# A change to a kernel

A Trainium2 kernel in raw Bass. Each change is traced through the code before it is run; then its result is given, and at the end why.

## The inputs

From the reference program:

~~~python
kernel_name = 'mk_xattn_ffn_d1_seqx_r2_2a6144'
~~~

The reference program's inputs, by name, type and shape:

~~~text
x: float32 [1, 4096, 512]
ctx_1024: float32 [1, 3202, 512]
L0_xattn_Wk: float32 [512, 512]
L0_xattn_Wv: float32 [512, 512]
L0_xattn_bv: float32 [512]
L0_xattn_Wq: float32 [512, 512]
L0_xattn_bq: float32 [512]
L0_xattn_Wo: float32 [512, 512]
L0_xattn_bo: float32 [512]
L0_ffn_w_router: float32 [512, 16]
L0_ffn_w_fc: float32 [16, 512, 256]
L0_ffn_w_gate: float32 [16, 512, 256]
L0_ffn_w_proj: float32 [16, 256, 512]
~~~

## The kernel

This version passes the check below. Parts that the changes do not touch are left out, as marked.

~~~python
from contextlib import ExitStack
import concourse.bass as bass
from concourse import mybir
ALU = mybir.AluOpType
ACT = mybir.ActivationFunctionType
AX_X = mybir.AxisListType.X
F32, F16, BF16, I32 = mybir.dt.float32, mybir.dt.float16, mybir.dt.bfloat16, mybir.dt.int32
P = 128
EPS = 1e-5
XN_S = 2.0 ** 10
W_S = 2.0 ** 10
CTX_S = 2.0 ** 7
PR_LN = 15
H_S = 2.0 ** 4
OV_S = 2.0 ** 10
LAST_S = 2.0 ** 2
LN2 = 0.6931471805599453
def three_passes(pe, out, stationary, moving, first, last):
    s_hi, s_lo = stationary
    m_hi, m_lo = moving
    pe.matmul(out, s_hi, m_hi, start=first, stop=False)
    pe.matmul(out, s_hi, m_lo, start=False, stop=False)
    return pe.matmul(out, s_lo, m_hi, start=False, stop=last)
def build(nc, x, ctx_in, Wk, Wv, bv, Wq, bq, Wo, bo, w_router, w_fc, w_gate, w_proj, out):
    _, T, D = x.shape
    S = ctx_in.shape[1]
    E, _, H = w_fc.shape
    KT = D // P
    NT = T // P
    G4 = 4
    NK = S // P
    TAIL = S - NK * P
    CAP = 2 * T // E
    SM = float(D) ** -0.5
    assert D == 512 and 0 < TAIL <= 2 and CAP == 512 and NK % G4 == 1 and H == 2 * P
    x_t = x.rearrange("a (n p) d -> (a n) p d", p=P)
    ctx2 = ctx_in.rearrange("a s d -> (a s) d")
    out_t = out.rearrange("a (n p) d -> (a n) p d", p=P)
    Y_PAD = T
    Y_LAST = T + CAP
    y_dram = nc.dram_tensor("y_dram", [T + CAP + E, D], F32, kind="Internal").ap()
    rows_dram = nc.dram_tensor("rows_dram", [T, 2 * D], F16, kind="Internal").ap()
    blocks_q = nc.dram_tensor("blocks_q", [P, 2 * D], F16, kind="Internal").ap()
    blocks_r = nc.dram_tensor("blocks_r", [P, 2 * D], F16, kind="Internal").ap()
    TW = 8
    tbl_dram = nc.dram_tensor("tbl_dram", [2 * E * CAP, TW], F32, kind="Internal").ap()
    with ExitStack() as whole:
        def sem(name):
            return whole.enter_context(nc.semaphore(name))
        def sb(name, shape, dt, ctx=whole):
            return ctx.enter_context(nc.sbuf_tensor(name, shape, dt))
# ... lines 52 to 56 left out
        PP = sb("PP", [P, NT, 2], F32)
# ... lines 58 to 67 left out
        with ExitStack() as attn:
            S_PAD = -(-S // 16) * 16
# ... lines 70 to 82 left out
def setup(nc, v):
# ... lines 84 to 91 left out
    NC = NK // G4
    assert NK == G4 * NC + 1
    with ExitStack() as c:
# ... lines 95 to 125 left out
        NB = 6
        bank = [c.enter_context(nc.psum_tensor(f"bank{i}", [P, 512], F32)) for i in range(NB)]
        turn = [c.enter_context(nc.psum_tensor(f"turn{i}", [P, 2 * D], F16)) for i in range(2)]
# ... lines 129 to 134 left out
        def item_bank(i):
            return bank[(i + 3) % NB]
# ... lines 137 to 140 left out
        def turned_to(kind, n):
            if kind == "x":
                return (qt, xrT)[n][:]
            return cT[:, (n // G4) % 2, :, (n % G4) * P:(n % G4 + 1) * P]
        def in_group(n):
            return range(G4 * n, min(G4 * (n + 1), NK))
# ... lines 147 to 162 left out
        with nc.Block() as block:
            @block.sync
            def _(sp):
                def load_w(w, W, done):
                    sp.dma_start(w[:], W.rearrange("(k p) d -> p k d", p=P)).then_inc(done, 16)
                def load_c(n):
                    sp.dma_start(c_raw[:, n % G4, :], ctx2[n * P:(n + 1) * P, :]).then_inc(s_c[n % G4], 16)
# ... lines 170 to 212 left out
            def _(act):
# ... lines 214 to 217 left out
                def ctx_high(n):
                    act.wait_ge(s_c[n % G4], 16 * (n // G4 + 2))
                    if n >= 2:
                        act.wait_ge(t_pe, job["c", n - 2] + 1)
                    act.activation(c16[:, n % 2, 0:D], c_raw[:, n % G4, :], ACT.Copy, scale=CTX_S).then_inc(c_hi, 1)
                def query_high(t):
                    if t:
                        act.wait_ge(t_pe, job["x", 0] + 1)
                    act.wait_ge(xs_ready, t + 1)
                    act.activation(q16[:, 0:D], xqs[:], ACT.Copy, scale=XN_S).then_inc(x_hi, 1)
                def item_high(n, kind, j, cols=512):
                    i = at[n, kind, j]
                    act.wait_ge(i_pe, i + 1)
                    out = kT[:, j, 512 * n:512 * n + cols] if kind == "k" else vv[:, G4 * n + j, 0, :]
                    act.activation(out, item_bank(i)[:, 0:cols], ACT.Copy, scale=1.0 / W_S).then_inc(i_hi, 1)
                def turned(kind, n):
                    i = job[kind, n]
                    if i % 2:
                        return
                    act.wait_ge(t_pe, i + 1)
                    act.activation(turned_to(kind, n), turn[0][:].rearrange("p (q c) -> p q c", c=P),
                                   ACT.Copy).then_inc(t_act, 1)
# ... lines 240 to 265 left out
                for n in range(NC):
                    late = None
                    for k in range(G4):
                        if G4 * (n + 1) + k < NK:
                            ctx_high(G4 * (n + 1) + k)
                        item_high(n, "k", k)
                        if late is not None:
                            turned("c", late)
                        late = G4 * (n + 1) + k if G4 * (n + 1) + k < NK else None
                        if k == 2 and n in x_after:
                            query_high(x_after[n])
                    item_high(n, "v", 0)
                    if late is not None:
                        turned("c", late)
                    for j in range(1, G4):
                        item_high(n, "v", j)
                        if j == 2 and n in x_after:
                            turned("x", x_after[n])
                for k in range(KT):
# ... lines 285 to 289 left out
            def _(dve):
                def ctx_low(n):
                    dve.wait_ge(c_hi, n + 1)
                    dve.scalar_tensor_tensor(out=c16[:, n % 2, D:2 * D], in0=c_raw[:, n % G4, :], scalar=CTX_S,
                                             in1=c16[:, n % 2, 0:D], op0=ALU.mult, op1=ALU.subtract).then_inc(c_lo, 1)
                def item_low(n, kind, j, cols=512):
                    i = at[n, kind, j]
                    dve.wait_ge(i_hi, i + 1)
                    high, low = (kT[:, h * KT + j, 512 * n:512 * n + cols] if kind == "k" else vv[:, G4 * n + j, h, :]
                                 for h in range(2))
                    dve.scalar_tensor_tensor(out=low, in0=item_bank(i)[:, 0:cols], scalar=1.0 / W_S, in1=high,
                                             op0=ALU.mult, op1=ALU.subtract).then_inc(i_lo, 1)
                def turned(kind, n):
                    i = job[kind, n]
                    if i % 2 == 0:
                        return
                    dve.wait_ge(t_pe, i + 1)
                    dve.tensor_copy(turned_to(kind, n), turn[1][:].rearrange("p (q c) -> p q c", c=P)).then_inc(t_dve, 1)
# ... lines 308 to 338 left out
                def query(t, k):
                    if k == 0:
                        dve.wait_ge(s_x, 16 * (t + 1))
                        dve.bn_stats(st6[:], xq[:])
                        dve.drain()
                        dve.bn_aggr(mv[:], st6[:])
                        dve.drain()
                        dve.tensor_scalar(var_e[:], mv[:, 1:2], EPS, None, ALU.add).then_inc(ve_ready, 1)
                    if k == 1:
                        dve.wait_ge(rstd_ready, t + 1)
                        dve.tensor_scalar(shift[:], mv[:, 0:1], rstd[:], 1.0, ALU.mult, ALU.subtract)
                        dve.drain()
                        dve.tensor_scalar(xqs[:], xq[:], rstd[:], shift[:], ALU.mult, ALU.subtract).then_inc(xs_ready, 1)
                    if k == 3:
                        dve.wait_ge(x_hi, t + 1)
                        dve.scalar_tensor_tensor(out=q16[:, D:2 * D], in0=xqs[:], scalar=XN_S, in1=q16[:, 0:D],
                                                 op0=ALU.mult, op1=ALU.subtract).then_inc(x_lo, 1)
# ... lines 356 to 369 left out
                for n in range(NC):
                    late = None
                    for k in range(G4):
                        if G4 * (n + 1) + k < NK:
                            ctx_low(G4 * (n + 1) + k)
                        item_low(n, "k", k)
                        if late is not None:
                            turned("c", late)
                        late = G4 * (n + 1) + k if G4 * (n + 1) + k < NK else None
                        if n in x_after:
                            query(x_after[n], k)
                    item_low(n, "v", 0)
                    if late is not None:
                        turned("c", late)
                    for j in range(1, G4):
                        item_low(n, "v", j)
                        if j == 2 and n in x_after:
                            turned("x", x_after[n])
                for k in range(KT):
# ... lines 389 to 391 left out
            def _(pe):
                def own_bank(i):
                    wait_for(pe, i_lo, i - NB + 1)
                    if i == 3:
                        pe.wait_ge(bo_done, 1)
                    elif 4 <= i < 4 + TAIL:
                        pe.wait_ge(vt_out, i - 3)
                def keys(n, k, cols=512):
                    i = at[n, "k", k]
                    own_bank(i)
                    for t in range(KT):
                        if n == 0 and k == 0:
                            pe.wait_ge(w_lo, KT + t + 1)
                        last = three_passes(pe, item_bank(i)[:, 0:cols],
                                            (m_w[:, t, 0, k * P:(k + 1) * P], m_w[:, t, 1, k * P:(k + 1) * P]),
                                            (cT[:, n % 2, t, 0:cols], cT[:, n % 2, KT + t, 0:cols]), t == 0, t == KT - 1)
                    last.then_inc(i_pe, 1)
                def values(n, j):
                    i = at[n, "v", j]
                    own_bank(i)
                    for t in range(KT):
                        last = three_passes(pe, item_bank(i)[:],
                                            (cT[:, n % 2, t, j * P:(j + 1) * P], cT[:, n % 2, KT + t, j * P:(j + 1) * P]),
                                            (g_w[:, t, 0, :], g_w[:, t, 1, :]), t == 0, t == KT - 1)
                    last.then_inc(i_pe, 1)
                def turns(kind, n):
                    i = job[kind, n]
                    if kind == "c":
                        pe.wait_ge(c_lo, n + 1)
                    else:
                        pe.wait_ge(x_lo, n + 1)
                    wait_for(pe, (t_act, t_dve)[i % 2], i // 2)
                    rows = c16[:, n % 2] if kind == "c" else q16[:]
                    for q in range(2 * KT):
                        last = pe.transpose(turn[i % 2][:, q * P:(q + 1) * P], rows[:, q * P:(q + 1) * P], ident16[:])
                    last.then_inc(t_pe, 1)
                def group_in(n):
                    for i in (max(job["c", m] for m in in_group(n)),):
                        pe.wait_ge(t_act, i // 2 + 1)
                        wait_for(pe, t_dve, (i + 1) // 2)
# ... lines 432 to 481 left out
                for n in range(NC):
# ... lines 483 to 487 left out
                    for j in range(G4):
                        values(n, j)
                        if j == 1 and n in x_after:
                            turns("x", x_after[n])
                group_in(NC)
# ... lines 493 to 496 left out
def wait_for(engine, semaphore, n):
    if not isinstance(n, int) or n > 0:
        engine.wait_ge(semaphore, n)
def attend(nc, v):
# ... lines 501 to 504 left out
    D, S, KT, NT, NK, TAIL, E, CAP, SM = (v[n] for n in ("D", "S", "KT", "NT", "NK", "TAIL", "E", "CAP", "SM"))
# ... lines 506 to 511 left out
    CH = 4
    NCH = -(-NK // CH)
    chunk = [(CH * c, min(CH * (c + 1), NK)) for c in range(NCH)]
    groups = ((0, 2 * CH), (2 * CH, 4 * CH), (4 * CH, NK))
    NG = len(groups)
    SKIP = float(1 << 20)
    BL = 32
    NB = P // BL
    assert TAIL == 2
    def group_of(tile):
        return [a <= tile < b for a, b in groups].index(True)
    with ExitStack() as c_:
        def buf(name, shape, dt):
            return sb(name, shape, dt, c_)
# ... lines 526 to 571 left out
        before = buf("before", [P, P], BF16)
# ... lines 573 to 585 left out
        sc = [c_.enter_context(nc.psum_tensor(f"sc{i}", [P, 512], F32)) for i in range(3)]
        acc = c_.enter_context(nc.psum_tensor("acc", [P, 512], F32))
        ps_m = c_.enter_context(nc.psum_tensor("ps_m", [P, 512], F32))
        ps_x = c_.enter_context(nc.psum_tensor("ps_x", [P, 512], F32))
        ps_y = c_.enter_context(nc.psum_tensor("ps_y", [P, 512], F32))
        turn = c_.enter_context(nc.psum_tensor("turn", [P, 2 * KT, P], F16))
# ... lines 592 to 629 left out
        with nc.Block() as block:
            @block.sync
            def _(sp):
                def load_xq(t):
                    wait_for(sp, q_xs, t - 2)
                    sp.dma_start(xq[:], x_t[bass.ds(t, 1)].rearrange("a p c -> p (a c)")).then_inc(q_ld, 16)
                def load_x(t):
                    sp.dma_start(x_in[:], x_t[bass.ds(t, 1)].rearrange("a p c -> p (a c)")).then_inc(x_ld, 16)
                def store_x1(t):
                    sp.wait_ge(x1_rdy, t + 1)
                    sp.dma_start(y_dram[bass.ds(P * t, P), :], x1[:]).then_inc(x1_out, 16)
                def store_rows(t):
                    sp.wait_ge(xs_lo, t + 1)
                    sp.dma_start(rows_dram[bass.ds(P * t, P), :], row16[:]).then_inc(r_out, 16)
                def blocks_in(dest, blocks, done):
                    for i in range(NB):
                        sp.dma_start(dest[BL * i:BL * (i + 1)].rearrange("d k (g c) -> d k g c", c=BL),
                                     blocks.rearrange("(g d) (k i c) -> i d k g c", d=BL, i=NB, c=BL)[i]).then_inc(done, 16)
                def turn_query(t):
                    sp.wait_ge(qb_rdy, t - 1)
                    sp.dma_start(blocks_q, q_bl[:]).then_inc(qb_out, 16)
                    sp.wait_ge(qb_out, 16 * (t - 1))
                    blocks_in(qt, blocks_q, q_in)
# ... lines 653 to 657 left out
                sp.dma_start(raw_p[:], w_proj[0].rearrange("(k p) d -> p k d", p=P)).then_inc(wp_in, 16)
                def step(t, post, more_x, more_q, turn_q):
                    if post:
                        store_x1(t - 1)
                        store_rows(t - 1)
                    if more_q:
                        load_xq(t + 3)
                    if turn_q:
                        turn_query(t + 2)
                    if more_x:
                        sp.wait_ge(xb_rdy, t + 1)
                        load_x(t + 1)
# ... lines 670 to 682 left out
            def _(pool):
# ... lines 684 to 700 left out
                def add_bias(t):
                    pool.wait_ge(x_ld, 16 * (t + 1))
                    wait_for(pool, x1_rdy, t)
                    pool.tensor_tensor(xb[:], x_in[:], bo_row[:], ALU.add)
                    for i in range(TAIL):
                        pool.drain()
                        pool.wait_ge(vr_rdy, TAIL * t + i + 1)
                        added = pool.tensor_tensor(xb[:], xb[:], v_rel[:, i, :], ALU.add)
                    added.then_inc(xb_rdy, 1)
                def deviation(t):
                    pool.wait_ge(mv_rdy, t + 1)
                    pool.tensor_tensor(rstd[:], var_e[:], nhalf[:], ALU.pow).then_inc(rs_rdy, 1)
# ... lines 713 to 725 left out
                def deviation_q(t):
                    pool.wait_ge(q_var, t - 1)
                    pool.tensor_tensor(rstd_q[:], var_q[:], nhalf[:], ALU.pow)
                    pool.drain()
                    pool.tensor_tensor(mr_q[:], mv_q[:, 0:1], rstd_q[:], ALU.mult)
                    pool.drain()
                    pool.tensor_tensor(shift_q[:], ones_f[:, 0:1], mr_q[:], ALU.subtract).then_inc(q_rstd, 1)
                def sums(t, h):
                    for c in range(1, NCH):
                        a, b = chunk[c]
                        pool.wait_ge(ex_rdy, NG * t + group_of(a) + 1)
                        before_it = s_T[h][:, 0:CH, :] if c == 1 else sum4[:, 0:b - a, :]
                        pool.tensor_tensor(sum4[:, 0:b - a, :], before_it, s_T[h][:, a:b, :], ALU.add)
                        pool.drain()
                    pool.tensor_tensor(sum4[:, 0:2, :], sum4[:, 0:2, :], sum4[:, 2:4, :], ALU.add)
                    pool.drain()
                    wait_for(pool, rs_pe, t)
                    pool.tensor_tensor(sum1[:], sum4[:, 0, :], sum4[:, 1, :], ALU.add).then_inc(sum_rdy, 1)
                def step(t, h, post, more, more_q, placed=True):
                    if post:
                        deviation(t - 1)
                    if more_q:
                        deviation_q(t + 2)
                    if post and placed:
                        scatter(t - 2)
                    add_bias(t)
                    if more:
                        sums(t + 1, 1 - h)
# ... lines 754 to 766 left out
            def _(act):
                def copied(t, h, c):
                    a, b = chunk[c]
                    act.wait_ge(sc_pe, NCH * t + c + 1)
                    if not isinstance(t, int) or t > 1:
                        act.wait_ge(p_lo, NG * (t - 2) + group_of(a) + 1)
                        act.wait_ge(sum_rdy, t - 1)
                    act.activation(s_T[h][:, a:b, :].rearrange("p k c -> p (k c)"), sc[c % 3][:, 0:(b - a) * P],
                                   ACT.Copy).then_inc(sc_cp, 1)
                def tail_exp(t):
                    act.wait_ge(st_rdy, t + 1)
                    wait_for(act, rinv_rdy, t)
                    act.activation(p_tail[:], s_tail[:], ACT.Exp, bias=e_bias[:], scale=SM / (XN_S * CTX_S)).then_inc(pt_rdy, 1)
                def exponentials(t, h, g):
                    a, b = groups[g]
                    act.wait_ge(sub_rdy, NG * t + g + 1)
                    act.activation(s_T[h][:, a:b, :], s_T[h][:, a:b, :], ACT.Exp, bias=e_bias[:],
                                   scale=SM / (XN_S * CTX_S)).then_inc(ex_rdy, 1)
                def high(t, h, g):
                    a, b = groups[g]
                    act.wait_ge(ex_rdy, NG * t + g + 1)
                    if not isinstance(t, int) or t > 1:
                        act.wait_ge(pv_part, NG * (t - 2) + g + 1)
                    act.activation(pT[h][:, 0, a:b, :], s_T[h][:, a:b, :], ACT.Copy).then_inc(p_hi, 1)
                def rows_high(t):
                    act.wait_ge(mv_rdy, t + 1)
                    wait_for(act, r_pe, t)
                    act.activation(xs2[:], x1[:], ACT.Identity, bias=neg_mean[:]).then_inc(xs_rdy, 1)
                    act.wait_ge(xs_rdy, t + 1)
                    act.wait_ge(rs_rdy, t + 1)
                    wait_for(act, r_out, 16 * t)
                    act.activation(row16[:, 0:D], xs2[:], ACT.Copy, scale=rstd[:]).then_inc(xs_hi, 1)
                def tail_values(t):
                    act.wait_ge(rinv_rdy, t + 1)
                    wait_for(act, xb_rdy, t)
                    for i in range(TAIL):
                        act.activation(v_rel[:, i, :], v_tail[:, i, :], ACT.Copy, scale=p_rel[:, i:i + 1]).then_inc(vr_rdy, 1)
                def rows_turned(t):
                    act.wait_ge(r_pe, t + 1)
                    wait_for(act, lg_pe, t)
                    act.activation(xrT[:], turn[:], ACT.Copy).then_inc(r_in, 1)
                def router_sum(t):
                    act.wait_ge(oh_rdy, t + 1)
                    act.activation(rex[:], lg[:], ACT.Exp, bias=negm[:],
                                   accum_out=s_exp[:])
                    act.activation(e_two[:], m12[:, 1:2], ACT.Exp, bias=negm[:]).then_inc(rx_done, 1)
                def query_high(t):
                    act.wait_ge(q_rstd, t - 1)
                    wait_for(act, qb_rdy, t - 2)
                    act.activation(xqs[:], xq[:], ACT.Identity, bias=shift_q[:], scale=rstd_q[:]).then_inc(q_xs, 1)
                    act.wait_ge(q_xs, t - 1)
                    act.activation(q16[:, 0:D], xqs[:], ACT.Copy, scale=XN_S).then_inc(q_hi, 1)
                def step(t, h, post, more, more_q, copies=True, placed=True):
                    for c in range(NCH if more and copies else 0):
                        copied(t + 1, 1 - h, c)
                        if c == 3 and post and placed:
                            router_sum(t - 2)
                        if c == 2 and post:
                            rows_high(t - 1)
                        if c == 4 and more_q:
                            query_high(t + 2)
                    if post and not more:
                        router_sum(t - 2)
                        rows_high(t - 1)
                        tail_values(t)
                    if more:
                        tail_values(t)
                    if post:
                        rows_turned(t - 1)
                    if more:
                        tail_exp(t + 1)
                        exponentials(t + 1, 1 - h, 0)
                        exponentials(t + 1, 1 - h, 1)
                        high(t + 1, 1 - h, 0)
                    if more:
                        exponentials(t + 1, 1 - h, 2)
                        high(t + 1, 1 - h, 1)
                    if post and not more:
                        router_sum(t - 1)
                    if more:
                        high(t + 1, 1 - h, 2)
                act.wait_ge(a_wr, 16)
                act.activation(w_r16[:, :, 0, :], w_r[:], ACT.Copy, scale=W_S).then_inc(wr_hi, 1)
                act.wait_ge(a_const, 13)
                for c in range(NCH):
                    copied(0, 0, c)
                for c in range(3):
                    copied(1, 1, c)
                tail_exp(0)
                exponentials(0, 0, 0)
                copied(1, 1, 3)
                high(0, 0, 0)
                exponentials(0, 0, 1)
                copied(1, 1, 4)
                high(0, 0, 1)
                exponentials(0, 0, 2)
                copied(1, 1, 5)
                high(0, 0, 2)
                copied(1, 1, 6)
                query_high(2)
                step(0, 0, False, True, True, False)
                step(1, 1, True, True, True, placed=False)
                with act.Fori(1, NT // 2 - 1) as m:
                    for h in range(2):
                        step(2 * m + h, h, True, True, True)
                step(NT - 2, 0, True, True, False)
                step(NT - 1, 1, True, False, False)
                rows_high(NT - 1)
                rows_turned(NT - 1)
                router_sum(NT - 1)
                act.wait_ge(rx_done, NT)
            @block.vector
            def _(dve):
                def maximum(t, h, c):
                    a, b = chunk[c]
                    if c:
                        dve.drain()
                        dve.wait_ge(sc_cp, NCH * t + c + 1)
                        so_far = s_T[h][:, 0:CH, :] if c == 1 else rm[:, 0:b - a, :]
                        dve.tensor_tensor(rm[:, 0:b - a, :], so_far, s_T[h][:, a:b, :], ALU.max)
                def complete(t):
                    dve.drain()
                    dve.tensor_tensor(rm[:, 0:2, :], rm[:, 0:2, :], rm[:, 2:4, :], ALU.max)
                    dve.drain()
                    dve.tensor_tensor(rm1[:], rm[:, 0, :], rm[:, 1, :], ALU.max).then_inc(rm_rdy, 1)
                def shift(t, h):
                    dve.wait_ge(mx_pe, t + 1)
                    dve.reduce_max(mx[:], ps_x[:, 0:P + TAIL], AX_X)
                    dve.drain()
                    dve.tensor_scalar(diag[:], ident[:], mx[:], None, ALU.mult).then_inc(dg_rdy, 1)
                    wait_for(dve, pt_rdy, t)
                    dve.tensor_scalar(s_tail[:], ps_x[:, P:P + TAIL], mx[:], None, ALU.subtract).then_inc(st_rdy, 1)
                    dve.wait_ge(mb_pe, t + 1)
                    dve.tensor_copy(m_b[:], ps_y[:, 0:P]).then_inc(mb_rdy, 1)
                    dve.drain()
                    for g, (a, b) in enumerate(groups):
                        dve.tensor_tensor(s_T[h][:, a:b, :], s_T[h][:, a:b, :], m_b[:].unsqueeze(1).to_broadcast([P, b - a, P]),
                                          ALU.subtract).then_inc(sub_rdy, 1)
                def low(t, h, g):
                    a, b = groups[g]
                    dve.wait_ge(p_hi, NG * t + g + 1)
                    dve.tensor_tensor(pT[h][:, 1, a:b, :], s_T[h][:, a:b, :], pT[h][:, 0, a:b, :], ALU.subtract).then_inc(p_lo, 1)
                def inverse(t):
                    dve.wait_ge(pt_rdy, t + 1)
                    dve.tensor_tensor(rs_v[:], p_tail[:, 0:1], p_tail[:, 1:2], ALU.add)
                    dve.drain()
                    dve.wait_ge(rs_pe, t + 1)
                    dve.tensor_tensor(rs_v[:], ps_y[:, P:P + 1], rs_v[:], ALU.add)
                    dve.drain()
                    dve.tensor_scalar(rs_v[:], rs_v[:], CTX_S, None, ALU.mult)
                    dve.drain()
                    dve.reciprocal(rinv[:], rs_v[:])
                    dve.drain()
                    wait_for(dve, vr_rdy, TAIL * t)
                    dve.tensor_scalar(p_rel[:], p_tail[:], rinv[:], None, ALU.mult).then_inc(rinv_rdy, 1)
                def residual(t):
                    dve.wait_ge(pv_part, NG * (t + 1))
                    dve.wait_ge(xb_rdy, t + 1)
                    wait_for(dve, x1_out, 16 * t)
# ... lines 926 to 935 left out
                def rows_low(t):
                    dve.wait_ge(xs_hi, t + 1)
                    dve.scalar_tensor_tensor(out=row16[:, D:2 * D], in0=xs2[:], scalar=rstd[:], in1=row16[:, 0:D],
                                             op0=ALU.mult, op1=ALU.subtract).then_inc(xs_lo, 1)
                def query_blocks(t):
                    dve.transpose(q_bl[:], q16[:]).then_inc(qb_rdy, 1)
                def choose(k, logits):
                    dve.reduce_max(m12[:, k:k + 1], logits[:], AX_X)
                    dve.drain()
                    dve.scalar_tensor_tensor(out=hit[:], in0=logits[:], scalar=m12[:, k:k + 1], in1=rev[:],
                                             op0=ALU.is_equal, op1=ALU.mult)
                    dve.drain()
                    dve.reduce_max(r12[:, k:k + 1], hit[:], AX_X)
                    dve.drain()
                    return dve.tensor_scalar(oh[:, k, :], rev[:], r12[:, k:k + 1], None, ALU.is_equal)
# ... lines 951 to 987 left out
                def query(t, c):
                    if c == 3:
                        wait_for(dve, q_xs, t - 2)
                        dve.wait_ge(q_ld, 16 * (t - 1))
                        dve.bn_stats(st_q[:], xq[:])
                        dve.drain()
                        dve.bn_aggr(mv_q[:], st_q[:])
                        dve.drain()
                        dve.tensor_scalar(var_q[:], mv_q[:, 1:2], EPS, None, ALU.add).then_inc(q_var, 1)
                    if c == 5:
                        dve.wait_ge(q_hi, t - 1)
                        dve.scalar_tensor_tensor(out=q16[:, D:2 * D], in0=xqs[:], scalar=XN_S, in1=q16[:, 0:D],
                                                 op0=ALU.mult, op1=ALU.subtract).then_inc(q_lo, 1)
                def step(t, h, post, more, more_q, placed=True):
                    if post:
                        residual(t - 1)
                    for c in range(NCH if more else 0):
                        maximum(t + 1, 1 - h, c)
                        if c == 0 and post and placed:
                            route(t - 2)
                        if c == 5 and post and placed:
                            place(t - 2)
                        if c == 2 and post:
                                rows_low(t - 1)
                        if more_q:
                            query(t + 2, c)
                    if not more:
                        route(t - 2)
                        place(t - 2)
                        rows_low(t - 1)
                    if more:
                        complete(t + 1)
                    inverse(t)
                    if more_q:
                        query_blocks(t + 2)
                    if more:
                        shift(t + 1, 1 - h)
                    if not more:
                        route(t - 1)
                    for g in range(NG if more else 0):
                        low(t + 1, 1 - h, g)
                dve.wait_ge(wr_hi, 1)
                dve.scalar_tensor_tensor(out=w_r16[:, :, 1, :], in0=w_r[:], scalar=W_S, in1=w_r16[:, :, 0, :],
                                         op0=ALU.mult, op1=ALU.subtract).then_inc(wr_lo, 1)
                dve.wait_ge(a_const, 13)
                for c in range(NCH):
                    maximum(0, 0, c)
                complete(0)
                shift(0, 0)
                for c in range(NCH):
                    maximum(1, 1, c)
                    query(2, c)
                    if c > 3:
                        low(0, 0, c - 4)
                complete(1)
                inverse(0)
                query_blocks(2)
                shift(1, 1)
                for g in range(NG):
                    low(1, 1, g)
                step(1, 1, True, True, True, False)
                with dve.Fori(1, NT // 2 - 1) as m:
                    for h in range(2):
                        step(2 * m + h, h, True, True, True)
                step(NT - 2, 0, True, True, False)
                step(NT - 1, 1, True, False, False)
                place(NT - 2)
                residual(NT - 1)
                rows_low(NT - 1)
                route(NT - 1)
                place(NT - 1)
                dve.wait_ge(tot_pe, 1)
                dve.tensor_copy(tot1[:], ps_y[:, 0:E])
            @block.tensor
            def _(pe):
                def query_of(t):
                    return xrT if isinstance(t, int) and t == 1 else qt
                def scores(t, c):
                    a, b = chunk[c]
                    q_t = query_of(t)
                    if c == 0 and (not isinstance(t, int) or t > 1):
                        pe.wait_ge(q_in, 16 * NB * (t - 1))
                    wait_for(pe, sc_cp, NCH * t + c - 2)
                    for n in range(a, b):
                        for k in range(KT):
                            keys_high, keys_low = (kT[:, h * KT + k, n * P:(n + 1) * P] for h in range(2))
                            last = three_passes(pe, sc[c % 3][:, (n - a) * P:(n - a + 1) * P], (keys_high, keys_low),
                                                (q_t[:, k, :], q_t[:, KT + k, :]), k == 0, k == KT - 1)
                    last.then_inc(sc_pe, 1)
                def tail_scores(t):
                    q_t = query_of(t)
                    wait_for(pe, st_rdy, t)
                    for k in range(KT):
                        three_passes(pe, ps_x[:, P:P + TAIL], (q_t[:, k, :], q_t[:, KT + k, :]),
                                     (kT[:, k, NK * P:S], kT[:, KT + k, NK * P:S]), k == 0, k == KT - 1)
                def greatest(t):
                    pe.wait_ge(rm_rdy, t + 1)
                    pe.transpose(ps_x[:, 0:P], rm1[:], ident[:]).then_inc(mx_pe, 1)
                def spread(t):
                    pe.wait_ge(dg_rdy, t + 1)
                    wait_for(pe, rinv_rdy, t)
                    pe.matmul(ps_y[:, 0:P], ones_f[:], diag[:], start=True, stop=True).then_inc(mb_pe, 1)
                def row_sum(t):
                    pe.wait_ge(sum_rdy, t + 1)
                    pe.wait_ge(mb_rdy, t + 1)
                    pe.matmul(ps_y[:, P:P + 1], sum1[:], ones_f[:, 0:1], start=True, stop=True).then_inc(rs_pe, 1)
                def rows_T(t):
                    pe.wait_ge(xs_lo, t + 1)
                    wait_for(pe, r_in, t)
                    for k in range(2 * KT):
                        last = pe.transpose(turn[:, k, :], row16[:, k * P:(k + 1) * P], ident16[:])
                    last.then_inc(r_pe, 1)
                def times_values(t, h, post, more):
                    wait_for(pe, x1_rdy, t)
                    ends = [b - 1 for a, b in groups]
                    for k in range(NK):
                        for g, (a, b) in enumerate(groups):
                            if k == a:
                                pe.wait_ge(p_lo, NG * t + g + 1)
                        last = three_passes(pe, acc[:], (pT[h][:, 0, k, :], pT[h][:, 1, k, :]),
                                            (vv[:, k, 0, :], vv[:, k, 1, :]), k == 0, k == NK - 1)
                        if k in ends:
                            last.then_inc(pv_part, 1)
                        if k == 0:
                            row_sum(t)
                        if more and k == 8:
                            greatest(t + 1)
                        if more and k == 11:
                            spread(t + 1)
                        if post and k == (2 if more else 8):
                            rows_T(t - 1)
                        if post and k == 16:
                            logits(t - 1)
                        if post and not more and k == NK - 1:
                            places(t - 1)
                def logits(t):
                    pe.wait_ge(r_in, t + 1)
                    wait_for(pe, idx_rdy, t)
                    for k in range(KT):
                        pe.matmul(ps_m[:, 0:2 * E], xrT[:, k, :], w_r16[:, k].rearrange("p h e -> p (h e)"),
                                  start=(k == 0), stop=False)
                    for k in range(KT):
                        last = pe.matmul(ps_m[:, 0:E], xrT[:, KT + k, :], w_r16[:, k, 0, :],
                                         start=False, stop=(k == KT - 1))
                    last.then_inc(lg_pe, 1)
                def places(t):
                    pe.wait_ge(oh_rdy, t + 1)
                    pe.matmul(ps_m[:, 0:2 * E], before[:], oh[:].rearrange("p k e -> p (k e)"), start=True, stop=False)
                    pe.matmul(ps_m[:, 0:2 * E], ones_b[:], acc_oh[:].rearrange("p k e -> p (k e)"),
                              start=False, stop=True).then_inc(pos_pe, 1)
                def step(t, h, post, more, placed=True):
                    for c in range(NCH if more else 0):
                        scores(t + 1, c)
                        if c == 4 and placed:
                            places(t - 2)
                    if more:
                        tail_scores(t + 1)
                    else:
                        places(t - 2)
                    times_values(t, h, post, more)
                pe.wait_ge(a_const, 13)
                for c in range(NCH):
                    scores(0, c)
                tail_scores(0)
                pe.wait_ge(sc_cp, NCH)
                for c in range(NCH):
                    scores(1, c)
                    if c == 1:
                        greatest(0)
                    if c == 2:
                        spread(0)
                tail_scores(1)
                pe.wait_ge(wr_lo, 1)
                times_values(0, 0, False, True)
                step(1, 1, True, True, False)
                with pe.Fori(1, NT // 2 - 1) as m:
                    for h in range(2):
                        step(2 * m + h, h, True, True)
                step(NT - 2, 0, True, True)
                step(NT - 1, 1, True, False)
                rows_T(NT - 1)
                logits(NT - 1)
                places(NT - 1)
                pe.wait_ge(idx_rdy, NT)
                pe.matmul(ps_y[:, 0:E], ones_b[:], acc_oh[:, 0, :], start=True, stop=True).then_inc(tot_pe, 1)
def experts(nc, v):
    sb, sem = v["sb"], v["sem"]
    w_fc, w_gate, w_proj, out_t = (v[n] for n in ("w_fc", "w_gate", "w_proj", "out_t"))
    y_dram, rows_dram, Y_PAD, Y_LAST = (v[n] for n in ("y_dram", "rows_dram", "Y_PAD", "Y_LAST"))
    tbl_dram, TW, T, ident, ident16 = v["tbl_dram"], v["TW"], v["T"], v["ident"], v["ident16"]
    D, KT, NT, E, CAP, H = (v[n] for n in ("D", "KT", "NT", "E", "CAP", "H"))
    raw_g, raw_f, raw_p, wg_in, wf_in, wp_in = (v[n] for n in ("raw_g", "raw_f", "raw_p", "wg_in", "wf_in", "wp_in"))
    R12, PP, P12, OH2, tot1 = (v[n] for n in ("R12", "PP", "P12", "OH2", "tot1"))
    J = CAP // P
    HT = H // P
    PER = 2
    Q = 32
    assert E <= Q
    NY = NT // PER
    with ExitStack() as c_:
        def buf(name, shape, dt):
            return sb(name, shape, dt, c_)
        y_sb = buf("y_sb", [P, NT, D], F32)
        last_o = buf("last_o", [3 * Q, D], F32)
        last_h = buf("last_h", [3 * Q, D], F16)
        last_3 = buf("last_3", [3 * Q, D], F16)
        w_ov = buf("w_ov", [P, NT, E], F32)
        w_two = buf("w_two", [P, NT, E], F32)
        w_3 = buf("w_3", [P, NT, 3 * Q], F16)
        wT = buf("wT", [3 * Q, NT, P], F16)
        rev_e = buf("rev_e", [P, E], F32)
        ov = buf("ov", [P, NT, 2], F32)
        t1m = buf("t1m", [P, E], F32)
        tsel = buf("tsel", [P, NT], F32)
        rr = buf("rr", [P, E, J], F32)
        e_row = buf("e_row", [P, E, J], F32)
        cmp = buf("cmp", [P, E, J], F32)
        up_t = buf("up_t", [P, E * J], F32)
# ... lines 1206 to 1224 left out
        pg = [c_.enter_context(nc.psum_tensor(f"pg{i}", [P, 512], F32)) for i in range(4)]
        po = [c_.enter_context(nc.psum_tensor(f"po{i}", [P, 512], F32)) for i in range(2)]
        tp = [c_.enter_context(nc.psum_tensor(f"tp{i}", [P, 2 * KT * P], F16)) for i in range(2)]
# ... lines 1228 to 1254 left out
        with nc.Block() as block:
            @block.sync
            def _(sp):
                def load_gf(e):
                    sp.dma_start(raw_g[:], w_gate[bass.ds(e, 1)].rearrange("a (k p) h -> p (a k) h", p=P)).then_inc(wg_in, 16)
                    sp.dma_start(raw_f[:], w_fc[bass.ds(e, 1)].rearrange("a (k p) h -> p (a k) h", p=P)).then_inc(wf_in, 16)
                def load_p(e):
                    sp.dma_start(raw_p[:], w_proj[bass.ds(e, 1)].rearrange("a (k p) d -> p (a k) d", p=P)).then_inc(wp_in, 16)
# ... lines 1263 to 1265 left out
                def step(m, b, more_gf, more_p):
                    e = 2 * m + b
                    if more_gf:
                        wait_for(sp, u_pe, 4 * e)
                        sp.wait_ge(wgl, 2 * (e + 2))
                        load_gf(e + 2)
                    if more_p:
                        sp.wait_ge(wpl, e + 1)
                        load_p(e + 1)
# ... lines 1275 to 1292 left out
            def _(pool):
# ... lines 1294 to 1299 left out
                def gather(e):
                    wait_for(pool, tp_pe, J * (e - 1))
                    for j in range(J):
                        pool.indirect_dma_start(rows[:, e % 2, 2 * D * j:2 * D * (j + 1)], None, rows_dram,
                                                bass.IndirectOffsetOnAxis(ap=gidx[:, e, j:j + 1], axis=0),
                                                bounds_check=T - 1, oob_is_err=False).then_inc(g0_in[j] if e == 0 else g_in[e % 2], 16)
                def scatter(e):
                    for j in range(J):
                        wait_for(pool, o_out[j], 16 * e)
                    for j in range(J):
                        pool.wait_ge(o_ev, J * e + j + 1)
                        pool.indirect_dma_start(y_dram, bass.IndirectOffsetOnAxis(ap=sidx[:, e, j:j + 1], axis=0),
                                                o_sb[:, e % 2, j, :], None, bounds_check=Y_LAST + E - 1, oob_is_err=True,
                                                compute_op=ALU.add).then_inc(o_out[j], 16)
# ... lines 1314 to 1325 left out
                def gf_high(e, b):
                    wait_for(act, u_pe, 4 * (e - 1))
                    act.wait_ge(wg_in, 16 * (e + 1))
                    act.activation(wg[:, b, :, 0, :], raw_g[:], ACT.Copy, scale=W_S).then_inc(wgh, 1)
                    act.wait_ge(wf_in, 16 * (e + 1))
                    act.activation(wf[:, b, :, 0, :], raw_f[:], ACT.Copy, scale=W_S).then_inc(wgh, 1)
                def p_high(e, b):
                    wait_for(act, o_pe, J * (e - 1))
                    act.wait_ge(wp_in, 16 * (e + 1))
                    act.activation(wp[:, b, :, 0, :], raw_p[:], ACT.Copy, scale=W_S).then_inc(wph, 1)
                def gate_tanh(e, h):
                    act.wait_ge(u_pe, 4 * e + 2 * h + 1)
                    wait_for(act, h_rdy, 2 * e)
                    act.activation(th[:, h, :], pg[2 * h][:], ACT.Tanh, scale=0.5 / (XN_S * W_S)).then_inc(th_rdy, 1)
                def rows_T(e, j, b):
                    act.wait_ge(tp_pe, J * e + j + 1)
                    act.activation(xT[:, b, j].rearrange("p h k c -> p (h k c)"), tp[j % 2][:],
                                   ACT.Copy).then_inc(xt_act, 1)
                def out_rows(e, j, b, bank=None):
                    act.wait_ge(p_rdy, e + 1)
                    act.wait_ge(o_pe, J * e + j + 1)
                    wait_for(act, o_out[j], 16 * (e - 1))
                    act.activation(o_sb[:, b, j, :], (bank or po[j % 2])[:], ACT.Copy, scale=p_now[:, b, j:j + 1]).then_inc(o_ev, 1)
# ... lines 1349 to 1351 left out
                def step(e, b, down, more):
                    if more:
                        gf_high(e + 1, 1 - b)
                    gate_tanh(e, 0)
                    gate_tanh(e, 1)
                    if more:
                        rows_T(e + 1, 0, 1 - b)
                    p_high(e, b)
                    if down:
                        out_rows(e - 1, 0, 1 - b)
                        out_rows(e - 1, 1, 1 - b)
                    if more:
                        rows_T(e + 1, 2, 1 - b)
                    if down:
                        out_rows(e - 1, 2, 1 - b)
                        out_rows(e - 1, 3, 1 - b)
# ... lines 1368 to 1396 left out
            def _(dve):
                def gf_low(e, b):
                    for raw, w, n in ((raw_g, wg, 1), (raw_f, wf, 2)):
                        dve.wait_ge(wgh, 2 * e + n)
                        dve.scalar_tensor_tensor(out=w[:, b, :, 1, :], in0=raw[:], scalar=W_S, in1=w[:, b, :, 0, :],
                                                 op0=ALU.mult, op1=ALU.subtract).then_inc(wgl, 1)
                def p_low(e, b):
                    dve.wait_ge(wph, e + 1)
                    dve.scalar_tensor_tensor(out=wp[:, b, :, 1, :], in0=raw_p[:], scalar=W_S, in1=wp[:, b, :, 0, :],
                                             op0=ALU.mult, op1=ALU.subtract).then_inc(wpl, 1)
                def rows_T(e, j, b):
                    dve.wait_ge(tp_pe, J * e + j + 1)
                    dve.tensor_copy(xT[:, b, j].rearrange("p h k c -> p (h k c)"), tp[j % 2][:]).then_inc(xt_dve, 1)
# ... lines 1410 to 1429 left out
                def table(lower, up, out):
                    dve.tensor_copy(up[:], lower[:, E * J:2 * E * J])
                    dve.drain()
                    low = lower[:, 0:E * J].rearrange("p (e j) -> p e j", j=J)
                    dve.tensor_tensor(grow[:], up[:].rearrange("p (e j) -> p e j", j=J), low, ALU.subtract)
                    dve.drain()
                    dve.tensor_tensor(grow[:], cmp[:], grow[:], ALU.mult)
                    dve.drain()
                    dve.tensor_tensor(out[:], grow[:], low, ALU.add)
                table(pg[0], up_t, g_tok)
                dve.drain()
# ... lines 1441 to 1488 left out
                def weights_now(e, b):
                    wait_for(dve, o_ev, J * (e - 1))
                    dve.tensor_copy(p_now[:, b, :], g_p[:, bass.ds(e, 1), :].rearrange("p a j -> p (a j)")).then_inc(p_rdy, 1)
                def step(e, b, more):
                    if more:
                        gf_low(e + 1, 1 - b)
                    hidden(e, 0, b)
                    hidden(e, 1, b)
                    weights_now(e, b)
                    if more:
                        rows_T(e + 1, 1, 1 - b)
                    p_low(e, b)
                    if more:
                        rows_T(e + 1, 3, 1 - b)
# ... lines 1503 to 1522 left out
            def _(pe):
                def up(m, b, u):
                    e, h, w = 2 * m + b, u // 2, (wg, wf)[u % 2]
                    if u == 0:
                        pe.wait_ge(xt_act, 2 * (e + 1))
                        pe.wait_ge(xt_dve, 2 * (e + 1))
                        wait_for(pe, h_rdy, 2 * e)
                    for k in range(KT):
                        last = three_passes(pe, pg[u][:].rearrange("p (j c) -> p j c", c=P),
                                            (w[:, b, k, 0, h * P:(h + 1) * P], w[:, b, k, 1, h * P:(h + 1) * P]),
                                            (xT[:, b, :, 0, k, :], xT[:, b, :, 1, k, :]), k == 0, k == KT - 1)
                    last.then_inc(u_pe, 1)
                def rows_T(e, m, j, b):
                    if isinstance(e, int) and e == 0:
                        pe.wait_ge(g0_in[j], 16)
                    elif j == 0:
                        pe.wait_ge(g_in[b], 16 * J * (m + b))
                    if j < 2:
                        wait_for(pe, (xt_act, xt_dve)[j % 2], 2 * e)
                    else:
                        pe.wait_ge((xt_act, xt_dve)[j % 2], 2 * e + 1)
                    for i in range(2 * KT):
                        last = pe.transpose(tp[j % 2][:, i * P:(i + 1) * P],
                                            rows[:, b, 2 * D * j + i * P:2 * D * j + (i + 1) * P], ident16[:])
                    last.then_inc(tp_pe, 1)
                def down(e, j, b):
                    if j == 0:
                        pe.wait_ge(h_rdy, 2 * (e + 1))
                        pe.wait_ge(wpl, e + 1)
                    wait_for(pe, o_ev, J * e + j - 1)
                    for k in range(HT):
                        last = three_passes(pe, po[j % 2][:],
                                            (hT[:, b, k, 0, j * P:(j + 1) * P], hT[:, b, k, 1, j * P:(j + 1) * P]),
                                            (wp[:, b, k, 0, :], wp[:, b, k, 1, :]), k == 0, k == HT - 1)
                    last.then_inc(o_pe, 1)
                def last_down(e, b):
                    pe.wait_ge(wpl, e + 1)
                    pe.wait_ge(o_ev, J * e)
                    for k in range(HT):
                        pe.wait_ge(h_rdy, 2 * e + k + 1)
                        for j in range(J):
                            last = three_passes(pe, last_bank[j][:],
                                                (hT[:, b, k, 0, j * P:(j + 1) * P], hT[:, b, k, 1, j * P:(j + 1) * P]),
                                                (wp[:, b, k, 0, :], wp[:, b, k, 1, :]), k == 0, k == HT - 1)
                            if k == HT - 1:
                                last.then_inc(o_pe, 1)
                def step(m, b, before, more):
                    for u in range(4):
                        up(m, b, u)
                    for half in range(2):
                        for j in range(2 * half, 2 * half + 2):
                            if more:
                                rows_T(2 * m + b + 1, m + b, j, 1 - b)
                        for j in range(2 * half, 2 * half + 2):
                            if before:
                                down(2 * m + b - 1, j, 1 - b)
# ... lines 1579 to 1610 left out
_INS = ["x", "ctx_1024", "L0_xattn_Wk", "L0_xattn_Wv", "L0_xattn_bv", "L0_xattn_Wq", "L0_xattn_bq", "L0_xattn_Wo",
        "L0_xattn_bo", "L0_ffn_w_router", "L0_ffn_w_fc", "L0_ffn_w_gate", "L0_ffn_w_proj"]
def kernel(**inputs):
# ... lines 1614 to 1619 left out
    for name in _INS:
        a = _np.ascontiguousarray(inputs[name])
        arrays[f"in_{name}_dram"] = a
        args.append(nc.dram_tensor(f"in_{name}_dram", a.shape, _mybir.dt.from_np(a.dtype), kind="ExternalInput").ap())
    out = nc.dram_tensor("out_0_dram", inputs["x"].shape, _mybir.dt.float32, kind="ExternalOutput").ap()
# ... lines 1625 to 1628 left out
~~~

## The check

Each version is built for the chip and then run in the instruction-level simulator with its race detector on. The run must end, and the outputs must be finite and agree with the reference within bounds. A version can fail by a data race, a semaphore race, a deadlock, NaN or inf, wrong values, a read of memory that it has not written, or a refusal by the build. The simulator fills memory that was never written with NaN and refuses most reads of bytes that still belong to an earlier tile.

## Change 1, to the kernel above

~~~diff
--- before.py
+++ after.py
@@ -853,15 +853,10 @@
                 for c in range(3):
                     copied(1, 1, c)
                 tail_exp(0)
-                exponentials(0, 0, 0)
-                copied(1, 1, 3)
-                high(0, 0, 0)
-                exponentials(0, 0, 1)
-                copied(1, 1, 4)
-                high(0, 0, 1)
-                exponentials(0, 0, 2)
-                copied(1, 1, 5)
-                high(0, 0, 2)
+                for g in range(NG):
+                    exponentials(0, 0, g)
+                    high(0, 0, g)
+                    copied(1, 1, 3 + g)
                 copied(1, 1, 6)
                 query_high(2)
                 step(0, 0, False, True, True, False)
@@ -1037,8 +1032,8 @@
                 for c in range(NCH):
                     maximum(1, 1, c)
                     query(2, c)
-                    if c > 3:
-                        low(0, 0, c - 4)
+                    if 2 <= c < 2 + NG:
+                        low(0, 0, c - 2)
                 complete(1)
                 inverse(0)
                 query_blocks(2)
@@ -1116,6 +1111,8 @@
                             spread(t + 1)
                         if post and k == (2 if more else 8):
                             rows_T(t - 1)
+                        if post and not more and k == 10:
+                            places(t - 2)
                         if post and k == 16:
                             logits(t - 1)
                         if post and not more and k == NK - 1:
@@ -1142,8 +1139,6 @@
                             places(t - 2)
                     if more:
                         tail_scores(t + 1)
-                    else:
-                        places(t - 2)
                     times_values(t, h, post, more)
                 pe.wait_ge(a_const, 13)
                 for c in range(NCH):
@@ -1152,9 +1147,9 @@
                 pe.wait_ge(sc_cp, NCH)
                 for c in range(NCH):
                     scores(1, c)
+                    if c == 0:
+                        greatest(0)
                     if c == 1:
-                        greatest(0)
-                    if c == 2:
                         spread(0)
                 tail_scores(1)
                 pe.wait_ge(wr_lo, 1)
~~~

### Trace

1. The diff, hunk by hunk.
 - Hunk 1 (scalar queue, prologue): `exponentials(0, 0, g)`, `high(0, 0, g)` and `copied(1, 1, 3 + g)` become a loop over g. Each copy now follows `high`. It touches `s_T`, `pT[0]`, the `sc` banks, `ex_rdy`, `p_hi` and `sc_cp`.
 - Hunk 2 (vector queue, prologue): `low(0, 0, ·)` moves from c = 4, 5, 6 to c = 2, 3, 4. It touches `pT[0]`, `p_hi` and `p_lo`.
 - Hunk 3 (tensor queue, `times_values`): `places(t - 2)` is added at k == 10 when `post and not more`. It touches `ps_m`, `oh_rdy` and `pos_pe`.
 - Hunk 4 (tensor queue, `step`): the `else: places(t - 2)` ahead of `times_values` is removed.
 - Hunk 5 (tensor queue, prologue): `greatest(0)` moves to c == 0 and `spread(0)` to c == 1. It touches `ps_x`, `ps_y`, `mx_pe` and `mb_pe`.

2. Constants. The ACT prologue copies chunks 0 to 2, then 3, 4, 5 and 6 of tile 1, so NCH = 7. With `NK % G4 == 1`, NK is 25. The groups are (0,8), (8,16), (16,25) and NG = 3. The loop's `3 + g` gives 3, 4, 5, and chunk 6 follows, so `sc_cp` is still incremented in chunk order.

3. Hunk 1: can ACT block on something that needs a later ACT instruction? `high(0, 0, g)` waits `ex_rdy >= g + 1`, from the instruction just before it on the same queue. Its `pv_part` wait is skipped for t = 0. `exponentials(0, 0, g)` waits `sub_rdy >= g + 1`, from `shift(0, 0)`, which precedes the DVE loop. `copied(1, 1, 3 + g)` waits `sc_pe >= 11 + g`. PE's `scores(1, 3 + g)` waits `sc_cp >= 7 + 3 + g - 2 = 8 + g`. For g = 0 that is 8, reached by the first tile-1 copy. For g = 2 it is 10, reached by `copied(1, 1, 2)`. No cycle arises here.

4. Hunk 2: the DVE trips.
 - c = 2: `maximum(1, 1, 2)` waits `sc_cp >= 10`, given by `copied(1, 1, 2)`. Then `low(0, 0, 0)` waits `p_hi >= 1`, from `high(0, 0, 0)`, which ACT now issues before chunk 3.
 - c = 3: `maximum` waits `sc_cp >= 11`, `query(2, 3)` increments `q_var`, and `low(0, 0, 1)` waits `p_hi >= 2`.
 - c = 4: `sc_cp >= 12`, then `p_hi >= 3`.
 - c = 5: `query(2, 5)` waits `q_hi >= 1` from `query_high(2)`, which waits `q_rstd >= 1`. That comes from the pool's `deviation_q(2)`, whose `q_var` was given at c = 3. The pool's prologue order is left out. Either order of `sums(0, ·)` and `deviation_q(2)` is served, because `ex_rdy` reaches 3 on ACT before `query_high(2)`.
 
 `low` reads `s_T[0]` after the exponentials and `pT[0]` after the high half, both covered by `p_hi`. The next `maximum` begins with `dve.drain()` and touches `rm` and `s_T[1]` only. Nothing fails.

5. Hunk 5: is `greatest(0)` after `scores(1, 0)` too early? It waits `rm_rdy >= 1`, from `complete(0)`, which needs `sc_cp` up to 7. PE has already passed `pe.wait_ge(sc_cp, NCH)`. `spread(0)` waits `dg_rdy >= 1`, which `shift(0, 0)` gives after `mx_pe`. No ACT work beyond tile 0 is required.

 The transpose into `ps_x[:, 0:P]` shares a bank with `tail_scores(0)` at columns P onward. Those sums are finished, since PE matmuls complete in program order. The PSUM page of the Trainium skill says clearing the written bits leaves data alone, so the tail scores survive. DVE reads the bank only after `mx_pe`. PE's next write there is `tail_scores(1)`, behind `st_rdy >= 1`, which the last `ps_x` read increments. This hunk is sound.

6. Hunks 3 and 4: which trips change? `more` is False only in `step(NT - 1, 1, True, False)`. Put t = NT - 1. The old PE order was `places(NT - 3)`, then `times_values` with `rows_T(NT - 2)` at k = 8, `logits(NT - 2)` at k = 16 and `places(NT - 2)` at k = 24. Now `places(NT - 3)` runs at k = 10, after `rows_T(NT - 2)`. The condition `post and k == (2 if more else 8)` fixes that order. Does the moved position satisfy its consumer?

7. The consumer side. DVE's `step` with `more` False issues `residual(NT - 2)`, then `route(t - 2)`, `place(t - 2)` and `rows_low(t - 1)`, that is `route(NT - 3)`, `place(NT - 3)`, `rows_low(NT - 2)`. What does PE need at k = 8? `rows_T(NT - 2)` starts with `pe.wait_ge(xs_lo, t + 1)`, so `xs_lo >= NT - 1`. The printed increment of `xs_lo` is in `rows_low`, one per tile, so this value needs `rows_low(NT - 2)`, which DVE issues after `place(NT - 3)`.

8. Does `place(NT - 3)` need `places(NT - 3)`? The body of `place` is left out. What is printed: `places` writes position counts to `ps_m` and increments `pos_pe`. The SBUF copy of those counts can be made only by DVE or ACT, since the Trainium skill's PSUM page says GpSimd and DMA cannot reach PSUM. The printed ACT step and helpers never wait on `pos_pe` or read `ps_m`. DVE is therefore the reader. `route(t)` cannot be that reader, because `places(t)` itself waits `oh_rdy >= t + 1`, the one-hots `choose` makes in the routing. In the steady step PE issues `places(t - 2)` at c == 4 and DVE runs `place(t - 2)` at c == 5, the matching pair. So `place(NT - 3)` must stand behind `pos_pe >= NT - 2`.

9. Following that: before this step `pos_pe` counts tiles 0 to NT - 4, which is NT - 3. DVE in `place(NT - 3)` needs NT - 2, while PE is held at k = 8 on `xs_lo >= NT - 1`. The increment DVE needs lies at k = 10 behind that wait on the same in-order PE queue. The increment PE needs lies in `rows_low(NT - 2)` behind `place(NT - 3)` on the DVE queue.

10. Could another path release either side? `route(NT - 3)` needs logits from step NT - 2, already issued at k = 16 there, so DVE does reach `place`. `residual(NT - 2)` needs `pv_part >= NG * (NT - 1)`, complete after `times_values(NT - 2)`. ACT's `rows_high(NT - 2)` can give `xs_hi`, but only DVE gives `xs_lo`. The end-of-step `places(t - 1)` is later still. Nothing breaks the ring.

11. Weighing: the prologue moves close on their waits. The moved `places(NT - 3)` forms a two-engine cycle with `place` and `rows_low` in the last step, on every schedule, before any output is complete. The only inferred link is the unseen wait in `place`, and the position matmul has no other possible reader. The forecast is a hang in the final attention step.

Verdict before the run: it deadlocks (chance of passing: 4 in 100).

### Result

The version deadlocked.

~~~text
DeadlockException: Deadlock detected!
simulate(): machine quiescent with 8 timeline(s) still parked — deadlock:
  Core 0: DVE waits for PE, PE waits for DVE.
  The program has branches, so an instruction said to be still to come may never run.
  Core 0: DVE is stuck at I-3382 (EventSemaphore, just before kernel.py:970): pos_pe (Sem184) is 29 and must be >= 30. PE I-6077 (Matmult, kernel.py:1133) would add 1, but comes 16 instructions after I-6060, where PE is stuck; 2 more instructions would add to it.
  Core 0: PE is stuck at I-6060 (EventSemaphore, just before kernel.py:1093): xs_lo (Sem178) is 30 and must be >= 31. DVE I-3396 (TensorScalarPtr, kernel.py:933) would add 1, but comes 13 instructions after I-3382, where DVE is stuck; 1 more instruction would add to it.
  Core 0: SP is stuck at I-1845 (DMACopy, kernel.py:643): xs_lo (Sem178) is 30 and must be >= 31. DVE I-3396 (TensorScalarPtr, kernel.py:933) would add 1, but comes 13 instructions after I-3382, where DVE is stuck; 1 more instruction would add to it.
  Core 0: ACT is stuck at I-2669 (EventSemaphore, just before kernel.py:803): rinv_rdy (Sem168) is 31 and must be >= 32. DVE I-3408 (TensorScalarPtr, kernel.py:916) would add 1, but comes 22 instructions after I-3382, where DVE is stuck.
  Core 0: PL is stuck at I-2191 (TensorTensor, kernel.py:716): idx_rdy (Sem185) is 29 and must be >= 30. DVE I-3394 (TensorTensor, kernel.py:982) would add 1, but comes 12 instructions after I-3382, where DVE is stuck; 2 more instructions would add to it.
~~~

## Trying a fix

Step 9 found this ring. With NT = 32, DVE in `place(29)` lacks `pos_pe` 30 (it is 29); PE in `rows_T(30)` lacks `xs_lo` 31 (it is 30). A repair must issue `places(t - 2)` before k == 8, still inside `times_values`.

~~~diff
--- before.py
+++ after.py
@@ -1112,5 +1112,5 @@
                         if post and k == (2 if more else 8):
                             rows_T(t - 1)
-                        if post and not more and k == 10:
+                        if post and not more and k == 6:
                             places(t - 2)
                         if post and k == 16:
~~~

At k == 6, `places(29)` waits only for `oh_rdy` 30, which `route(29)` gives from logits issued one step earlier. Then `place(29)` and `rows_low(30)` can run and release `rows_T(30)` at k == 8. `ps_m` is a bank apart from `acc`, and `logits(30)` stays behind `idx_rdy` 30. The count of `pos_pe` is unchanged. The remaining risk is a race or deadlock in the tail that the hang hid; the waits recounted there close, so it weighs little. Chance of passing: 95 in 100.

The patched version passed the check.

The run confirms that `places(29)` ahead of `rows_T(30)` ends the hang; the patched version was not run on a chip. It cures the fault and gives up only the place at k == 10. No run tested a prologue hunk alone. "must issue `places(t - 2)` before k == 8" is too strong: the ring opens wherever `places(29)` stands ahead of `rows_T(30)` on PE, and by the printed waits `rows_low(30)` ahead of `place(29)` on DVE would open it too (not run). That `route(29)` raises `oh_rdy` is likely, resting on left-out lines.

## Why change 1 failed

Rule, from the code: a `wait_ge` holds back everything behind it on its queue until the semaphore has reached the value named. In the passing kernel, `rows_T` at k == 8 was harmless because `places(t - 2)` stood before `times_values`.

A chip would hang too (not run): the waits are the program's own, and the Trainium skill's page on debugging hangs names unsatisfiable semaphore waits as a cause.

The trace in hindsight. Steps 7 to 9 decided it, and they hold. Step 8 inferred the wait inside the left-out `place` from the PSUM access rules and the issue order; the message confirms that DVE waits on `pos_pe` ahead of the `xs_lo` increment. Step 4 left the pool's prologue order open. The patched version keeps the prologue changes of steps 3 to 5 and passes, so in the simulator those do not hang.

To carry over. When a producer is moved later on an in-order queue, list every wait it now stands behind, and check whether the engine that satisfies such a wait first needs the moved producer, directly or through other engines; do this for the last, special-cased trip as well as the steady one.
